# Retimed step schedule for the layer-0 batch chores (samples, row reads, windows, first-edge moves, turns) and a later slot for the layer-0 mean on VectorE

A Trainium2 kernel in raw Bass, reviewed for correctness before it was run.

## The reference

~~~python
import numpy as np
import jax
import jax.numpy as jnp
def _softmax(x, axis=-1):
    return jax.nn.softmax(x, axis=axis)
def _gelu(x):
    return jax.nn.gelu(x, approximate=True)
def _silu(x):
    return jax.nn.silu(x)
def _sigmoid(x):
    return jax.nn.sigmoid(x)
def _layernorm(x, axis=-1, eps=1e-05):
    m = jnp.mean(x, axis=axis, keepdims=True)
    v = jnp.var(x, axis=axis, keepdims=True)
    return (x - m) / jnp.sqrt(v + eps)
def _scatter_add(tgt, idx, src, axis=0):
    return tgt.at[idx].add(src)
def _segment_sum(src, seg, n):
    return jax.ops.segment_sum(src, seg, n)
kernel_name = 'mk_gnn_preln_d1_gnn_r16_510f3c'
def setup_inputs(seed: int=0):
    np.random.seed(seed)
    _w = jnp.asarray
    def _rec_inputs():
        import jax
        import jax.numpy as jnp
        _gk = jax.random.key(seed)
        x = -0.000202 + 1 * jax.random.normal(jax.random.fold_in(_gk, 1), (6250, 128), jnp.float32)
        _s = jax.random.randint(jax.random.fold_in(_gk, 2), (100000,), 0, 6250, jnp.int32)
        _d = jax.random.randint(jax.random.fold_in(_gk, 3), (100000,), 0, 6250, jnp.int32)
        _loop = jnp.arange(6250, dtype=jnp.int32)
        src = jnp.concatenate([_s, _d, _loop])
        dst = jnp.concatenate([_d, _s, _loop])
        _o = jnp.argsort(dst, stable=True)
        src = src[_o]
        dst = dst[_o]
        return (x, src, dst)
    x, src, dst = _rec_inputs()
    def _L0_gnn_setup():
        import jax, jax.numpy as jnp
        import numpy as np
        N = 3125
        E = 50000
        IN_C, HID_C, OUT_C = (128, 256, 128)
        EPS = 1e-05
        def _lin_params(key, out_f, in_f, bias=True):
            kw, kb = jax.random.split(key)
            bound = 1.0 / np.sqrt(in_f)
            W = jax.random.uniform(kw, (out_f, in_f), jnp.float32, -bound, bound)
            if bias:
                b = jax.random.uniform(kb, (out_f,), jnp.float32, -bound, bound)
                return (W, b)
            return (W, None)
        def _mean_agg(x, src, dst, n):
            msg_sum = jax.ops.segment_sum(x[src], dst, num_segments=n)
            cnt = jax.ops.segment_sum(jnp.ones((src.shape[0], 1), x.dtype), dst, num_segments=n)
            return msg_sum / jnp.maximum(cnt, 1.0)
        def _sage_conv(x, src, dst, Wl, bl, Wr):
            agg = _mean_agg(x, src, dst, x.shape[0])
            out = agg @ Wl.T + bl + x @ Wr.T
            return out
        def _batch_norm(x, gamma, beta):
            mu = jnp.mean(x, axis=0)
            var = jnp.mean(jnp.square(x - mu), axis=0)
            return (x - mu) * jax.lax.rsqrt(var + EPS) * gamma + beta
        key = jax.random.key(seed)
        ks = jax.random.split(key, 12)
        x = jax.random.normal(ks[0], (N, IN_C), jnp.float32)
        edge_index = jax.random.randint(ks[1], (2, E), 0, N, dtype=jnp.int64)
        Wl0, bl0 = _lin_params(ks[2], HID_C, IN_C)
        Wr0, _ = _lin_params(ks[3], HID_C, IN_C, bias=False)
        Wl1, bl1 = _lin_params(ks[4], HID_C, HID_C)
        Wr1, _ = _lin_params(ks[5], HID_C, HID_C, bias=False)
        Wl2, bl2 = _lin_params(ks[6], OUT_C, HID_C)
        Wr2, _ = _lin_params(ks[7], OUT_C, HID_C, bias=False)
        gamma0 = jnp.ones((HID_C,), jnp.float32)
        beta0 = jnp.zeros((HID_C,), jnp.float32)
        gamma1 = jnp.ones((HID_C,), jnp.float32)
        beta1 = jnp.zeros((HID_C,), jnp.float32)
        return {'x': x, 'edge_index': edge_index, 'Wl0': Wl0, 'bl0': bl0, 'Wr0': Wr0, 'gamma0': gamma0, 'beta0': beta0, 'Wl1': Wl1, 'bl1': bl1, 'Wr1': Wr1, 'gamma1': gamma1, 'beta1': beta1, 'Wl2': Wl2, 'bl2': bl2, 'Wr2': Wr2}
    _L0_gnn_all = _L0_gnn_setup()
    _L0_gnn_in = {k: v for k, v in _L0_gnn_all.items() if k in ('Wl0', 'bl0', 'Wr0', 'gamma0', 'beta0', 'Wl1', 'bl1', 'Wr1', 'gamma1', 'beta1', 'Wl2', 'bl2', 'Wr2')}
    del _L0_gnn_all
    return {'x': x, 'src': src, 'dst': dst, 'L0_gnn_Wl0': _L0_gnn_in['Wl0'], 'L0_gnn_bl0': _L0_gnn_in['bl0'], 'L0_gnn_Wr0': _L0_gnn_in['Wr0'], 'L0_gnn_gamma0': _L0_gnn_in['gamma0'], 'L0_gnn_beta0': _L0_gnn_in['beta0'], 'L0_gnn_Wl1': _L0_gnn_in['Wl1'], 'L0_gnn_bl1': _L0_gnn_in['bl1'], 'L0_gnn_Wr1': _L0_gnn_in['Wr1'], 'L0_gnn_gamma1': _L0_gnn_in['gamma1'], 'L0_gnn_beta1': _L0_gnn_in['beta1'], 'L0_gnn_Wl2': _L0_gnn_in['Wl2'], 'L0_gnn_bl2': _L0_gnn_in['bl2'], 'L0_gnn_Wr2': _L0_gnn_in['Wr2']}
def reference(x, src, dst, L0_gnn_Wl0, L0_gnn_bl0, L0_gnn_Wr0, L0_gnn_gamma0, L0_gnn_beta0, L0_gnn_Wl1, L0_gnn_bl1, L0_gnn_Wr1, L0_gnn_gamma1, L0_gnn_beta1, L0_gnn_Wl2, L0_gnn_bl2, L0_gnn_Wr2):
    import jax
    import jax.numpy as jnp
    def _L0_gnn_ref(x, edge_index, Wl0, bl0, Wr0, gamma0, beta0, Wl1, bl1, Wr1, gamma1, beta1, Wl2, bl2, Wr2):
        import jax, jax.numpy as jnp
        import numpy as np
        N = 3125
        E = 50000
        IN_C, HID_C, OUT_C = (128, 256, 128)
        EPS = 1e-05
        def _lin_params(key, out_f, in_f, bias=True):
            kw, kb = jax.random.split(key)
            bound = 1.0 / np.sqrt(in_f)
            W = jax.random.uniform(kw, (out_f, in_f), jnp.float32, -bound, bound)
            if bias:
                b = jax.random.uniform(kb, (out_f,), jnp.float32, -bound, bound)
                return (W, b)
            return (W, None)
        def _mean_agg(x, src, dst, n):
            msg_sum = jax.ops.segment_sum(x[src], dst, num_segments=n)
            cnt = jax.ops.segment_sum(jnp.ones((src.shape[0], 1), x.dtype), dst, num_segments=n)
            return msg_sum / jnp.maximum(cnt, 1.0)
        def _sage_conv(x, src, dst, Wl, bl, Wr):
            agg = _mean_agg(x, src, dst, x.shape[0])
            out = agg @ Wl.T + bl + x @ Wr.T
            return out
        def _batch_norm(x, gamma, beta):
            mu = jnp.mean(x, axis=0)
            var = jnp.mean(jnp.square(x - mu), axis=0)
            return (x - mu) * jax.lax.rsqrt(var + EPS) * gamma + beta
        src, dst = (edge_index[0], edge_index[1])
        h = _sage_conv(x, src, dst, Wl0, bl0, Wr0)
        h = jax.nn.relu(_batch_norm(h, gamma0, beta0))
        h = _sage_conv(h, src, dst, Wl1, bl1, Wr1)
        h = jax.nn.relu(_batch_norm(h, gamma1, beta1))
        h = _sage_conv(h, src, dst, Wl2, bl2, Wr2)
        return jax.nn.log_softmax(h, axis=-1)
    edge_index = jnp.stack([src, dst])
    h = jnp.maximum(_layernorm(x, axis=-1), 0.0)
    x = x + _L0_gnn_ref(h, edge_index, L0_gnn_Wl0, L0_gnn_bl0, L0_gnn_Wr0, L0_gnn_gamma0, L0_gnn_beta0, L0_gnn_Wl1, L0_gnn_bl1, L0_gnn_Wr1, L0_gnn_gamma1, L0_gnn_beta1, L0_gnn_Wl2, L0_gnn_bl2, L0_gnn_Wr2)
    return x
_drawn_inputs = setup_inputs
def setup_inputs(seed=0):
    import zlib
    import numpy as np
    out = dict(_drawn_inputs(seed))
    spreads = {'L0_gnn_gamma0': (1.0, 0.6),
     'L0_gnn_beta0': (0.0, 0.8),
     'L0_gnn_gamma1': (1.0, 0.6),
     'L0_gnn_beta1': (0.0, 0.8)}
    factors = {'L0_gnn_Wl0': 3.239,
     'L0_gnn_bl0': 8.0,
     'L0_gnn_Wl1': 3.851,
     'L0_gnn_bl1': 8.0,
     'L0_gnn_bl2': 8.0}
    for name, (base, spread) in spreads.items():
        noise = np.random.default_rng([zlib.crc32(name.encode()), seed]).standard_normal(out[name].shape)
        drawn = base * np.exp(spread * noise) if base else spread * noise
        out[name] = jnp.asarray(drawn.astype(out[name].dtype))
    for name, factor in factors.items():
        out[name] = (out[name] * factor).astype(out[name].dtype)
    return out
~~~

## The kernel before

This version passed the check below.

Parts that the change does not touch are left out, as marked.

~~~python
from contextlib import ExitStack
import concourse.bass as bass
from concourse import mybir
from concourse.alu_op_type import AluOpType as ALU
F32 = mybir.dt.float32
F16 = mybir.dt.float16
I32 = mybir.dt.int32
U32 = mybir.dt.uint32
ACT = mybir.ActivationFunctionType
AX = mybir.AxisListType
P = 128
GD = 2
BD = 250
GPB = BD // GD
HE = 64
GPS = 10
NST = -(-GPB // GPS)
NCELL = 3
EPS = 1e-5
S0 = 1024.0
GPH = 20
NHOT = 4
NBT = 4
NTAB = 8
NG1 = 4
NG2 = 2
WIN = 31
WT = (9, 9, 9, 10)
WE = 1280
RPG = 9
NGOT = 2
NEAR = 3
class Tally:
    def __init__(self):
        self.n = 0
    def up(self):
        self.n += 1
        return self.n
def gnn_program(nc, n_edges, x, pairs, dst_rows, samples, const_f, iota_h, WlT, WrT, vecs, out):
    N, F0 = x.shape
    E = n_edges
    EP = pairs.shape[0] * pairs.shape[1]
    R = dst_rows.shape[0]
    NA = -(-N // P)
    LAST = N - P * (NA - 1)
    NB = N // BD
    NT = -(-E // P)
    FULL = NA - 1
    assert N % BD == 0 and GPS * NA <= 512 and NT * P <= EP and NB >= NG1 + 4
    flat_pairs = pairs.rearrange("r c two -> (r c) two")
    pe, dve, act, pool, sp = nc.tensor, nc.vector, nc.scalar, nc.gpsimd, nc.sync
    batches = [(0, 1)]
    while batches[-1][1] < NB:
        batches.append((batches[-1][1], min(NB, batches[-1][1] + NBT)))
    batch_of = {c: q for q, (c0, c1) in enumerate(batches) for c in range(c0, c1)}
    def slot_uses(q, k):
        return sum(c1 - c0 > k for c0, c1 in batches[:q + 1])
    chores = {}
    for k, c in enumerate(range(*batches[1])):
        chores[5 + k] = ("shift", 1, c)
        chores[12 + k] = ("turn", 1, c)
    chores.update({3: ("ends", 1, 0), 9: ("tile", 1, 0), 10: ("place", 1, 0), 11: ("table", 1, 0)})
    for q in range(1, len(batches)):
        t0 = NST * batches[q][0]
        scans, rows, reads = ((11, 12, 14, 15), 18, (24, 25, 27, 28)) if q == 1 else ((3, 5, 8, 10), 14, (17, 19, 22, 24))
        chores[t0 + 9] = ("count", q, 0)
        if q + 1 < len(batches):
            for k, c in enumerate(range(*batches[q + 1])):
                chores[t0 + scans[k]] = ("sample", q + 1, c)
                chores[t0 + reads[k]] = ("row", q + 1, c)
                chores[t0 + 38 + k] = ("shift", q + 1, c)
                chores[t0 + (48, 49, 50, 54)[k]] = ("turn", q + 1, c)
            chores.update({t0 + rows: ("rows", q + 1, 0), t0 + 30: ("windows", q + 1, 0), t0 + 31: ("firsts", q + 1, 0),
                           t0 + 34: ("ends", q + 1, 0), t0 + 42: ("tile", q + 1, 0), t0 + 43: ("place", q + 1, 0),
                           t0 + 47: ("table", q + 1, 0)})
    chores[2] = ("firsts", 1, 0)
    turn_step = {c: t for t, (what, _, c) in chores.items() if what == "turn"}
    quarters = [(NA * k // 4, NA * (k + 1) // 4) for k in range(4)]
    quarter_from = {a0: k for k, (a0, _) in enumerate(quarters)}
    SPH = GPH // GPS
    NHB = -(-NST // SPH)
    groups = [(a0, min(4, FULL - a0), P) for a0 in range(0, FULL, 4)] + [(FULL, 1, LAST)]
    NG = len(groups)
    group_of = {a: g for g, (a0, n, _) in enumerate(groups) for a in range(a0, a0 + n)}
    vec_groups = [g for g in range(NG - 1) if g % 3 == 2]
    act_groups = [g for g in range(NG) if g not in vec_groups]
    ln_at = {(4 + g) if 4 + g < NST else NST + (4 + g - NST): g for g in range(NG)}
    xcuts = [FULL * k // 4 for k in range(4)] + [NA]
    x_parts = [[(a0, a1, r) for a0, a1, r in ((xcuts[k], min(xcuts[k + 1], FULL), P), (FULL, xcuts[k + 1], LAST))
                if a0 < a1] for k in range(4)]
    def step_groups(i):
        return min(GPS, GPB - GPS * i)
    def hot_of(t):
        return NHB * (t // NST) + t % NST // SPH
    def last_step(h):
        return NST * (h // NHB) + min(NST, SPH * (h % NHB) + SPH) - 1
    loose = list(range(NB - 2 - NG1, NB - 2))
    gathered = [[], loose, loose[0:NG2]]
    W = 8 * len(loose)
    wins = [[2 * loose.index(b) + h for b in gathered[layer] for h in range(2)] for layer in range(3)]
    gbase = [0, 0, len(wins[1])]
    rounds = [[(n, k, t) for n, k in enumerate(wins[layer]) for t in range(RPG)] for layer in range(3)]
    rbase = [0, 0, len(rounds[1])]
    rowf = [0, 512, 256]
    def tiles_of(t):
        return [(t, j) for j in range(4)] + ([(t + 1, 3)] if t == RPG - 1 else [])
    landed = {}
    n = [0] * NGOT
    for layer in (1, 2):
        for r, (_, _, t) in enumerate(rounds[layer]):
            n[r % NGOT] += 16 * len(tiles_of(t))
            landed[layer, r] = n[r % NGOT]
    orders = [list(range(NB))] + [[c for c in o if c not in gathered[layer]]
                                  for layer, o in ((1, list(range(NB))[::-1]), (2, list(range(NB))))]
    visits = [(layer, c) for layer in range(3) for c in orders[layer]]
    vbase = [0, NB, NB + len(orders[1])]
    visit_of = [{c: vbase[layer] + j for j, c in enumerate(orders[layer])} for layer in range(3)]
    slot_of = [{c: c % 2 for c in orders[0]}]
    for layer in (1, 2):
        first = slot_of[-1][orders[layer][0]]
        slot_of.append({c: (first + j) % 2 for j, c in enumerate(orders[layer])})
        assert all(slot_of[layer][c] == slot_of[layer - 1][c] for c in orders[layer][0:2])
    ring_in = {}
    for s in range(2):
        n = 0
        for layer in (1, 2):
            for j, c in enumerate(orders[layer]):
                if slot_of[layer][c] == s:
                    n += j >= 2
                    ring_in[layer, c] = 16 * n
    sweeps = [[], [], []]
    for layer in (1, 2):
        D = len(orders[layer])
        alone = D % 2 or 2 * (layer == 1)
        sweeps[layer] = [[j, j + 1] for j in range(0, D - alone, 2)] + [[j] for j in range(D - alone, D)]
    sweep_of = [{j: u for u, js in enumerate(k) for j in js} for k in sweeps]
    sbase = [0, 0, len(sweeps[1])]
    def swept(layer, u):
        return NB + sbase[layer] + u + 1
    def places(layer, u):
        js = sweeps[layer][u]
        t0 = NA * (js[0] - 2)
        if len(js) == 2:
            return [(t0 + 2 * a + part, a, (part,)) for a in range(NA) for part in range(2)]
        return [(t0 + a, a, (0, 1)) for a in range(NA)]
    dense_lin = [{}, {}, {}]
    for layer, a0 in ((1, NA // 4), (2, NA // 4)):
        o = orders[layer]
        for u, js in enumerate(sweeps[layer][1:]):
            for k, j in enumerate(sweeps[layer][u]):
                dense_lin[layer][NA * (js[0] - 2) + a0 + k * (NA if len(js) == 2 else NA // 4)] = [o[j]]
    dense_lin[1][NA * (len(orders[1]) - 3) + NA - 8] = [orders[1][-1]]
    dense_lin[2][NA * (len(orders[2]) - 3) + NA - 8] = [orders[2][-1]]
    begin = [0, NA - NA // 4, 2 * NA]
    ends_at = [0, NA * (len(orders[1]) - 2) - 12, NA * (len(orders[2]) - 2) - 40]
    take, fold, turn_at, lin_at, hot_at = ([{} for _ in range(3)] for _ in range(5))
    for layer in (1, 2):
        nh = len(rounds[layer]) + 2
        work = [0]
        for t in range(begin[layer], ends_at[layer]):
            work.append(work[-1] + 1 + 4 * len(dense_lin[layer].get(t, [])))
        at = [begin[layer] + min(k for k in range(len(work)) if work[k] * nh >= work[-1] * h) for h in range(nh)]
        assert len(set(at)) == nh
        for r in range(len(rounds[layer])):
            take[layer].setdefault(at[r], []).append(r)
        for n, k in enumerate(wins[layer]):
            e = RPG * (n + 1)
            fold[layer].setdefault(at[e - 1] + NEAR, []).append(n)
            turn_at[layer].setdefault(at[e], []).append(n)
# ... lines 170 to 182 left out
    made0[NB, 5] = NB - 2
    firsts_steps = [t for t, (what, _, _) in chores.items() if what == "firsts"]
    def made_before(t):
        return sum(NST * c + i < t for c, i in made0)
# ... lines 187 to 192 left out
    TG = NST * (NB - 2)
    npair = -(-NA // 2)
    nquad = -(-NA // 4)
    with ExitStack() as ctx:
        def sb(name, shape, dt=F32):
            return ctx.enter_context(nc.sbuf_tensor(name, shape, dt))
        def sem(name):
            return ctx.enter_context(nc.semaphore(name))
        C_dram = nc.dram_tensor("c_blocks", [NB, P, NA * BD], F16).ap()
        rc_dram = nc.dram_tensor("rc_row", [N], F32).ap()
        cells = [ctx.enter_context(nc.psum_tensor(f"cells{k}", [P, 2, 512], F32)) for k in range(NCELL)]
        bank = [cells[k][:, j, :] for k in range(NCELL) for j in range(2)] + \
            [ctx.enter_context(nc.psum_tensor(f"bank{i}", [P, 512], F32))[:, :] for i in (6, 7)]
        Z = sb("Z", [P, 2, NA * P])
# ... lines 207 to 232 left out
        last_i = sb("last_i", [P, NB], U32)
        firsts = sb("firsts", [P, NB])
        cut = sb("cut", [P, GD + 1])
        epsc = sb("epsc", [P, 1])
# ... lines 237 to 259 left out
        X = Z[:, 1, :].rearrange("p (a f) -> p a f", a=NA)
        HOT = GPH * (NA + P)
# ... lines 262 to 334 left out
        tables = [None] + [nc.dram_tensor(f"table{k}", [N, rowf[k]], F16).ap() for k in (1, 2)]
# ... lines 336 to 360 left out
        def sync_layer0():
# ... lines 362 to 375 left out
            for c in range(NB + 1):
                if c >= 1:
                    rcb_load(c - 1)
                for t in range(NST * c, NST * (c + 1)):
                    what, q, _ = chores.get(t, ("", 0, 0))
                    if what == "count":
                        counts_store(q)
# ... lines 383 to 394 left out
        def pool_rows(q):
            c0, c1 = batches[q]
            pool.wait_ge(v_row, q + 1)
            for c in range(c0, c1):
                k = c - c0
                if q > 0 and slot_uses(q - 1, k):
                    pool.wait_ge(a_inrow, batches[max(p for p in range(q) if batches[p][1] - batches[p][0] > k)][0]
                                 + k + 1)
# ... lines 403 to 434 left out
        def pool_round(layer, r):
# ... lines 436 to 438 left out
            elif r == 0:
                pool.wait_ge(d_table[layer], table_dmas)
            for i, (tile, j) in enumerate(tiles_of(t)):
                o = 40 * k + 4 * tile + j
                pool.indirect_dma_start(
                    out=got[layer][:, 5 * (r % NGOT) + i, :], out_offset=None, in_=tables[layer],
                    in_offset=bass.IndirectOffsetOnAxis(ap=src_i[:, o:o + 1], axis=0)).then_inc(d_got[r % NGOT], 16)
        def pool_layer0():
# ... lines 447 to 460 left out
            for t in range(NST * NB):
                what, q, _ = chores.get(t, ("", 0, 0))
                if what == "rows":
                    pool_rows(q)
                elif what == "windows":
                    pool_windows(q)
                elif what == "ends":
                    pool_ends(q)
                elif what == "place" and q > 1:
                    pool_place(q)
                if t in ln_at and ln_at[t] in act_groups:
                    pool_lo(ln_at[t])
                if t == TG - 20:
# ... lines 474 to 547 left out
        def act_layer0():
# ... lines 549 to 553 left out
            for c in range(NB + 1):
                for i in range(NST):
                    t = NST * c + i
                    if c < NB:
                        n = step_groups(i)
                        act.wait_ge(t_cells, 2 * t + 2)
                        if i == 0 and c >= 2:
                            act.wait_ge(t_agg, c - 1)
                            act.wait_ge(d_store[c % 2], 16 * (c // 2))
# ... lines 563 to 565 left out
                    if b is not None:
# ... lines 567 to 570 left out
                        for m in range(2):
                            act.activation(Z[:, m, BD * b:BD * b + BD], bank[MISC0][:, BD * m:BD * m + BD], ACT.Identity,
                                           bias=bias[0][:, m:m + 1]).then_inc(a_z, 1)
                    what, q, b = chores.get(t, ("", 0, 0))
                    if what == "sample":
                        act_sample(b)
                    elif what == "row":
                        act_row(q, b)
                    elif what == "turn":
                        act_turn(q, b)
                    if t == 1:
# ... lines 582 to 604 left out
                    elif t in (TG + 8, TG + 11):
                        act_group_count((t - TG - 8) // 3)
                    if t in ln_at and ln_at[t] in act_groups:
                        act_relu(ln_at[t])
                    if 1 <= c <= NG and i == 6:
                        a0, n, r = groups[c - 1]
                        w = (n - 1) * P + r
# ... lines 612 to 646 left out
        def dve_windows(q, own):
# ... lines 648 to 651 left out
            dve.scalar_tensor_tensor(first_i[:, c0:c1], row_i[:, c0:c1], 256.0, off[:, c0:c1],
                                     ALU.mult, ALU.add).then_inc(v_first, 1)
            dve.scalar_tensor_tensor(firsts[:, c0:c1], row_i[:, c0:c1], 256.0, off[:, c0:c1],
                                     ALU.mult, ALU.add).then_inc(v_firsts, 1)
        def dve_ends(q):
# ... lines 657 to 753 left out
        def dve_hot(c, i):
# ... lines 755 to 762 left out
            for v, o, w in ((1, hot_src(h), P), (0, hot_pos(h), NA)):
                place = tab[:, c % NTAB, v, g0:g0 + 2 * q].rearrange("p (q t) -> p q t", t=2)
                ins = dve.tensor_tensor(o[:, 0:q, :, :], iota2[:, 0:w, :].unsqueeze(1).to_broadcast((P, q, w, 2)),
                                        place.unsqueeze(2).to_broadcast((P, q, w, 2)), ALU.is_equal)
            ins.then_inc(v_hot, 1)
        def dve_mean(v, banks, scale, sums_no, col=0):
# ... lines 769 to 812 left out
        def spread_words(layer, i):
            F = wl[layer].shape[2]
            if layer == 2 and i < 2:
                return gsum[:, F * i:F * i + F].bitcast(I32)
            o = F * (0, 1, 2, 3, 0, 1)[i] if layer == 1 else 512 + F * (i - 2)
# ... lines 818 to 823 left out
        def dve_spread(layer, own):
            F = wl[layer].shape[2]
            sums, low, high, inverse = (spread_words(layer, i) for i in range(2, 6))
            dve.wait_ge(t_sums, layer)
            dve.tensor_scalar(sums.bitcast(F32), bank[MISC0][:, 0:F], 2.0 ** 15 * 1.01, 1e-30,
                              ALU.mult, ALU.max).then_inc(v_own, 1)
            dve.wait_ge(v_own, own.up())
            dve.tensor_scalar(low, sums, 0x7F800000, None, ALU.bitwise_and).then_inc(v_own, 1)
            dve.wait_ge(v_own, own.up())
            dve.tensor_scalar(high, low, -1.0, float(268 << 23), ALU.mult, ALU.add).then_inc(v_own, 1)
            dve.wait_ge(v_own, own.up())
            for k in range(2):
                dve.tensor_tensor(wl[layer][:, k, :], wl[layer][:, k, :], high.bitcast(F32),
                                  ALU.mult).then_inc(v_own, 1)
                dve.wait_ge(v_own, own.up())
            dve.tensor_scalar(inverse.bitcast(F32), low.bitcast(F32), 2.0 ** -14, None, ALU.mult).then_inc(v_sums, 1)
        def dve_stats(layer, b):
            if layer == 0:
                dve.wait_ge(a_z, 2 * (b + 1))
            else:
                dve.wait_ge(v_z1, lins[1].index(b) + 1)
            for m in range(2):
                dve.bn_stats(st[:, m, b, :], Z[:, m, BD * b:BD * b + BD]).then_inc(v_stats, 1)
        def dve_last_stats():
            b = NB - 1
            for m in range(2):
                dve.wait_ge(a_z, 2 * NB - 1 + m)
                dve.bn_stats(st[:, m, b, :], Z[:, m, BD * b:BD * b + BD]).then_inc(v_stats, 1)
                dve.wait_ge(v_stats, 2 * NB - 1 + m)
                dve.bn_aggr(mv[:, m, :], st[:, m, 0:NB, :]).then_inc(v_aggr, 1)
        def dve_bases(own):
            dve.wait_ge(d_const, 16)
            dve.tensor_scalar(base_i[:, 0:1], thr[:, 0:1], 1.0 / GD, None, ALU.mult).then_inc(v_own, 1)
            dve.wait_ge(v_own, own.up())
            dve.tensor_scalar(base_i[:, 1:2], base_i[:, 0:1], 2, None, ALU.logical_shift_right).then_inc(v_own, 1)
            dve.wait_ge(v_own, own.up())
            dve.scalar_tensor_tensor(base[:, 0:1], base_i[:, 1:2], -4.0, base_i[:, 0:1], ALU.mult, ALU.add).then_inc(v_own, 1)
            dve.wait_ge(v_own, own.up())
            dve.tensor_scalar(base[:, 1:2], base[:, 0:1], float(WIN), float(BD * loose[0]),
                              ALU.mult, ALU.add).then_inc(v_own, 1)
            own.up()
            dve.tensor_scalar(base[:, 5:6], base[:, 0:1], 2.5, WIN - 0.5, ALU.is_ge, ALU.add).then_inc(v_own, 1)
            own.up()
            dve.tensor_scalar(base[:, 6:7], base[:, 0:1], 2.5, -60000.0, ALU.is_ge, ALU.mult).then_inc(v_own, 1)
            dve.wait_ge(v_own, own.up())
            dve.scalar_tensor_tensor(base[:, 2:3], base_i[:, 1:2], BD / 2.0, base[:, 1:2], ALU.mult, ALU.add).then_inc(v_own, 1)
            dve.wait_ge(v_own, own.up())
            dve.tensor_scalar(base[:, 3:4], base[:, 2:3], -1.0, None, ALU.mult).then_inc(v_own, 1)
            own.up()
            dve.tensor_scalar(base[:, 4:5], base[:, 2:3], -0.5, None, ALU.add).then_inc(v_own, 1)
            dve.wait_ge(v_own, own.up())
            dve.tensor_scalar(base[:, 6:7], base[:, 6:7], 30000.0, None, ALU.add).then_inc(v_own, 1)
            own.up()
            dve.memset(gt[:, :], 0.0).then_inc(v_base, 1)
        def dve_group_tables():
            for i, (b, out) in enumerate(((7, src_i), (2, loc))):
                dve.wait_ge(t_gtab, i + 1)
                dve.tensor_copy(out[:, :].rearrange("p (k t j) -> p t k j", t=10, j=4),
                                bank[b][:, 0:10 * W].rearrange("p (t k j) -> p t k j", t=10, j=4)).then_inc(v_src, 1)
        def dve_group_hot(layer, n):
            k = wins[layer][n]
            dve.wait_ge(v_src, 2)
            if gbase[layer] + n >= 2:
                dve.wait_ge(t_round, RPG * (gbase[layer] + n - 1))
            at = loc[:, 40 * k:40 * k + 40].rearrange("p (q t) -> p q t", t=2)
            dve.tensor_tensor(ghot(layer, n), iota2[:, 0:32, :].unsqueeze(1).to_broadcast((P, 20, 32, 2)),
                              at.unsqueeze(2).to_broadcast((P, 20, 32, 2)), ALU.is_equal).then_inc(v_ghot, 1)
        def dve_group_mean(layer, n, own):
            k = wins[layer][n]
            F = rowf[layer] // 2
            b = bank[sum_bank[layer]]
            mean = gsum[:, 0:F]
            dve.wait_ge(d_rcg, 64)
            dve.wait_ge(t_round, RPG * (gbase[layer] + n + 1))
            if gbase[layer] + n:
                dve.wait_ge(t_gturn, gbase[layer] + n)
            dve.tensor_scalar(mean, b[:, 0:F], rcg[:, k:k + 1], None, ALU.mult).then_inc(v_own, 1)
            dve.wait_ge(v_own, own.up())
            dve.scalar_tensor_tensor(mean, b[:, F:2 * F], rcg[:, k:k + 1], mean, ALU.mult, ALU.add).then_inc(v_gsum, 1)
        dve_own = Tally()
        def dve_layer0():
            own = dve_own
            dve_bases(own)
            dve_rows(0, own)
            dve_lnstats(0, own)
            dve_windows(0, own)
            dve_rows(1, own)
            dve_ends(0)
            dve_lnstats(1, own)
            dve_shift(0, 0)
            dve_tile(0)
            dve_place(0)
            dve_table(0, own)
            for c in range(NB + 1):
                for i in range(NST):
                    t = NST * c + i
                    if c < NB and i % SPH == 0:
                        dve_hot(c, i)
                    if c >= 2 and i == 2:
                        dve_mean(c - 2, [AGG0], 1.0 / S0, c - 1)
                    if t == 0:
                        dve_lnstats(2, own)
                    elif t == 2:
                        dve_windows(1, own)
                        dve_lnstats(3, own)
                        dve_lnscales(own, 1)
                    elif t == 4:
                        dve_count(0, own)
                    elif t == 6:
                        dve.wait_ge(d_w, 16 * 7)
                        dve.tensor_scalar(wr[0][:, :, :], wr[0][:, :, :], 1.0 / S0, None, ALU.mult).then_inc(v_wr0, 1)
                    if t in ln_at and ln_at[t] in vec_groups:
                        dve_norm(ln_at[t])
                    what, q, b = chores.get(t, ("", 0, 0))
                    if what == "rows":
                        dve_rows(q, own)
                    elif what == "windows":
                        dve_windows(q, own)
                    elif what == "ends":
                        dve_ends(q)
                    elif what == "shift":
                        dve_shift(q, b)
                    elif what == "tile":
                        dve_tile(q)
                    elif what == "place" and q <= 1:
                        dve_place(q)
                    elif what == "table":
                        dve_table(q, own)
                    elif what == "count":
                        dve_count(q, own)
                    b = made0.get((c, i - (8 if c < NB else 4)))
                    if b is not None:
                        dve_stats(0, b)
                    if c == NB and i == 2:
                        heads = [c0 for c0, _ in batches]
                        dve.wait_ge(v_count, len(batches))
                        dve.tensor_copy(tot[:, NB:NB + 1], tot[:, 0:1]).then_inc(v_own, 1)
                        dve.wait_ge(v_own, own.up())
                        for c0 in heads[1:-1]:
                            dve.tensor_tensor(tot[:, NB:NB + 1], tot[:, NB:NB + 1], tot[:, c0:c0 + 1],
                                              ALU.add).then_inc(v_own, 1)
                            dve.wait_ge(v_own, own.up())
                        dve.tensor_tensor(tot[:, NB:NB + 1], tot[:, NB:NB + 1], tot[:, heads[-1]:heads[-1] + 1],
                                          ALU.add).then_inc(v_own, 1)
                        own.up()
                        parts_at = [batches[q][0] + 1 for q in range(len(batches)) if loose_part(q)]
                        dve.tensor_scalar(tot[:, NB + 1:NB + 2], tot[:, parts_at[0]:parts_at[0] + 1], -1.0, None,
                                          ALU.mult).then_inc(v_own, 1)
                        dve.wait_ge(v_own, own.up())
                        for k in parts_at[1:-1]:
                            dve.tensor_tensor(tot[:, NB + 1:NB + 2], tot[:, NB + 1:NB + 2], tot[:, k:k + 1],
                                              ALU.subtract).then_inc(v_own, 1)
                            dve.wait_ge(v_own, own.up())
                        dve.tensor_tensor(tot[:, NB + 1:NB + 2], tot[:, NB + 1:NB + 2],
                                          tot[:, parts_at[-1]:parts_at[-1] + 1], ALU.subtract).then_inc(v_tot, 1)
                    if (c, i) == (NB - 5, 4):
                        dve_norms(0, own)
                    elif (c, i) == (NB - 5, 10):
                        dve_absolute(1, own)
                    elif (c, i) == (NB - 4, 3):
                        dve_norms(1, own)
                    elif (c, i) == (NB - 4, 8):
                        dve_absolute(2, own)
                    elif (c, i) == (NB - 3, 9):
                        dve_spread(1, own)
                    elif (c, i) == (NB - 2, 9):
                        dve_spread(2, own)
                    elif (c, i) == (NB - 1, 9):
                        dve.wait_ge(t_isp, 1)
                        for m in range(2):
                            dve.tensor_copy(isp1[:, m:m + 1], bank[MISC0][:, 256 + P * m:256 + P * m + 1]).then_inc(v_isp, 1)
                    elif (c, i) == (NB, 4):
                        dve.wait_ge(t_isp, 2)
                        dve.tensor_copy(isp[:, :], bank[MISC0][:, P:P + 1]).then_inc(v_isp, 1)
            dve_mean(NB - 1, [AGG0], 1.0 / S0, NB)
            dve.wait_ge(t_tot, 1)
            dve.tensor_scalar(cut[:, 0:1], bank[5][:, 0:1], float(E), None, ALU.is_equal).then_inc(v_own, 1)
            dve.wait_ge(v_own, own.up())
            dve.scalar_tensor_tensor(flag[:, :], bank[5][:, 1:2], 0.0, cut[:, 0:1], ALU.is_equal, ALU.mult).then_inc(v_flag, 1)
            dve_last_stats()
        def pe_bank_read(t):
            pe.wait_ge(a_tab, turned_before(t))
            pe.wait_ge(v_last, moved_before(t))
            if made_before(t):
                pe.wait_ge(a_z, 2 * made_before(t))
            if h0_before(t):
                pe.wait_ge(a_h0, h0_before(t))
        def pe_turn(q, c):
            k = c - batches[q][0]
            pe.wait_ge(v_table, q + 1)
            if c:
                pe_bank_read(turn_step[c])
            else:
                pe.wait_ge(v_last, 1)
            pe.transpose(bank[MISC0][:, 0:P], wrk[:, 1, k, :], ident)
            pe.transpose(bank[MISC0][:, P:2 * P], wrk[:, 2, k, :], ident).then_inc(t_turn, 1)
        def pe_ends(q, t):
            c0, c1 = batches[q]
            pe.wait_ge(v_firsts, q + 1)
            if q:
                pe_bank_read(t)
            pe.matmul(bank[MISC0][0:P - 1, 2 * P:2 * P + c1 - c0], ident[:, 1:P], firsts[:, c0:c1],
                      start=True, stop=True).then_inc(t_ends, 1)
        def pe_cells(c, i):
# ... lines 1028 to 1058 left out
        def pe_round(layer, r):
# ... lines 1060 to 1066 left out
            g = ghot(layer, n)
            for i, (tile, j) in enumerate(tiles_of(t)):
                ins = pe.matmul(b[32 * j:32 * j + 32, 0:rowf[layer]], g[:, 2 * tile + j // 2, :, j % 2],
                                got[layer][:, 5 * (r % NGOT) + i, :], start=(tile == 0), stop=(tile == WT[j] - 1))
            ins.then_inc(t_round, 1)
        def pe_group_turn(layer, n):
# ... lines 1073 to 1078 left out
        def pe_sizes(layer):
            F = wl[layer].shape[2]
# ... lines 1081 to 1084 left out
        def pe_inverse(layer):
            F = wl[layer].shape[2]
# ... lines 1087 to 1103 left out
        def pe_layer0():
# ... lines 1105 to 1107 left out
            for c in range(NB + 1):
                work = [(a, part) for a in range(NA) for part in range(2)]
                done = 0
                for i in range(NST):
# ... lines 1112 to 1115 left out
                    if b is not None:
# ... lines 1117 to 1123 left out
                        pe_linear0(b)
                    what, q, b = chores.get(t, ("", 0, 0))
                    if what == "turn":
                        pe_turn(q, b)
                    elif what == "firsts":
                        pe_ends(q, t)
                    if c >= 1:
# ... lines 1131 to 1140 left out
                        if i == NST - 1:
                            ins.then_inc(t_agg, 1)
                    if 1 <= c <= NG and i == 6:
                        a0, n, r = groups[c - 1]
                        parts_here(pe, c - 1)
# ... lines 1146 to 1170 left out
        def general():
# ... lines 1172 to 1178 left out
            table = [nc.dram_tensor(f"rows{k}", [N, w], F32).ap() for k, w in enumerate((P, 2 * P, 2 * P))]
            rows = parts[:, :].bitcast(F32).rearrange("p (a f) -> p a f", a=NA)
            nin = 1 + sum(len(k) for k in x_parts) + 6
            nk = [1, 2, 2]
# ... lines 1183 to 1196 left out
            def sync_general():
# ... lines 1198 to 1206 left out
                for layer in range(3):
# ... lines 1208 to 1211 left out
                    for a0, a1, r in ((0, FULL, P), (FULL, NA, LAST)):
                        src = X[0:r, a0:a1, :] if layer == 0 else rows[0:r, a0:a1, :]
                        sp.dma_start(table[layer][a0 * P:a0 * P + (a1 - a0) * r, :]
                                     .rearrange("(a p) f -> p a f", p=r), src).then_inc(g_tab, 16)
                sp.wait_ge(g_tab, 16 * 6)
                for a0, a1, r in ((0, FULL, P), (FULL, NA, LAST)):
                    sp.dma_start(rows[0:r, a0:a1, 0:P], x[a0 * P:a0 * P + (a1 - a0) * r, :]
                                 .rearrange("(a p) f -> p a f", p=r)).then_inc(g_in, 16)
                for a in range(NA):
# ... lines 1221 to 1241 left out
            def dve_general():
# ... lines 1243 to 1293 left out
                for a in range(NA):
# ... lines 1295 to 1304 left out
                    dve.scalar_tensor_tensor(dd[0:r, a % 4, 0, :], dd[0:r, a % 4, 0, :], sm[0:r, 2, a:a + 1],
                                             rows[0:r, a, 0:P], ALU.subtract, ALU.add).then_inc(g_fin, 1)
            def act_general():
                quiet(act)
                act.wait_ge(g_var, NA)
                act.activation(rsx[:, 1, :], gen_m[:, :, 1], ACT.Sqrt, bias=epsc[:, 0:1]).then_inc(g_std, 1)
                for layer in range(3):
# ... lines 1312 to 1324 left out
                    for a in range(NA):
# ... lines 1326 to 1329 left out
                        else:
                            act.copy(rows[0:r, a, :], bank[0][0:r, 0:256]).then_inc(g_row, 1)
                    for c in range(NB):
                        act.wait_ge(g_lin, NB * layer + c + 1)
# ... lines 1334 to 1420 left out
        def pe_sums(layer, u, view, a, part, halves=(0, 1)):
            r = P if a < FULL else LAST
            js = sweeps[layer][u]
            for m, b in enumerate(agg_banks(layer, u)):
# ... lines 1425 to 1430 left out
                else:
                    ins = pe.matmul(bank[b][:, 0:BD], lhs, blk[slot_of[layer][orders[layer][js[0]]]][0:r, a, :],
                                    start=(a, part) == (0, 0), stop=(a, part) == (FULL, 1))
            if part == 1 and a + 1 in quarter_from and halves != (0,):
                ins.then_inc(t_part, 1)
            elif part == 1 and a == FULL:
                ins.then_inc(t_agg if halves != (0,) else t_half, 1)
        def bn_vector(layer, own):
# ... lines 1439 to 1609 left out
        def pe_layer1():
# ... lines 1611 to 1625 left out
            for u in range(1, len(sweeps[1])):
                pe.wait_ge(v_mean, vbase[1] + sweeps[1][u - 1][0])
                for t, a, summed in places(1, u):
                    if u == len(sweeps[1]) - 1:
                        for m, a2, part in halved[4 * a:4 * a + 4]:
                            if (m, part) == (0, 0) and a2 in quarter_from:
                                quarter_here(1, u, quarter_from[a2])
                            pe_sums(1, u, wide, a2, part, (m,))
                    else:
                        if a in quarter_from and summed[0] == 0:
                            quarter_here(1, u, quarter_from[a])
                        for part in summed:
# ... lines 1638 to 1659 left out
        while a0 < NA:
            n = min(2, NA - a0)
            if a0 + n == NA and n == 2 and LAST < P:
                n = 1
            r = P if a0 + n < NA else LAST
# ... lines 1665 to 1670 left out
        fin_at = {}
        ends = {}
        u = 0
        for j in range(2, D2):
            ends[j] = []
            for p in fin_places[j]:
                made = sum(len(products(2, t)) for t in range(p - 5))
                fin_at[p] = []
                while u < len(units) and units[u][3] <= min(made, NB - 1):
                    fin_at[p].append(u)
                    u += 1
                ends[j] += fin_at[p]
        ends[D2] = list(range(u, len(units)))
        unit_acts = [sum(k[1] for k in units[:i + 1]) for i in range(len(units))]
        def out_store(u):
# ... lines 1686 to 1689 left out
        def sync_layer2():
# ... lines 1691 to 1696 left out
            for u in range(len(sweeps[2])):
                after = sweeps[2][u + 1] if u + 1 < len(sweeps[2]) else []
                for k in range(4):
                    for j in after:
                        block_load(2, j, k)
                    if u and k == 1 and len(sweeps[2][u]) == 2:
                        for i in ends[sweeps[2][u][0]]:
                            out_store(i)
                for j in after:
                    rcb_load(v + j)
                if u:
                    for i in ends[sweeps[2][u][-1]]:
                        out_store(i)
            for i in ends[D2]:
                out_store(i)
            for s in range(4):
# ... lines 1713 to 1725 left out
        def act_layer2():
# ... lines 1727 to 1741 left out
            for t in range(NA * (D2 - 2)):
                for n in turn_at[2].get(t - 1, []):
                    act_gmean(2, n, isp[:, 0:1])
                act_logs(fin_at.get(t - 2, []))
            act_logs(ends[D2])
        def dve_add(b):
            i = lins[2].index(b)
# ... lines 1749 to 1784 left out
        def dve_layer2():
# ... lines 1786 to 1802 left out
            dve_add(lins[2][-1])
            dve_finals(ends[D2], own)
        def pe_linear2(b):
            i = lins[2].index(b)
# ... lines 1807 to 1821 left out
        def pe_layer2():
# ... lines 1823 to 1832 left out
            for u in range(1, len(sweeps[2])):
                pe.wait_ge(v_mean, vbase[2] + sweeps[2][u - 1][0])
                for t, a, summed in places(2, u):
                    if a in quarter_from and summed[0] == 0:
                        quarter_here(2, u, quarter_from[a])
                    for part in summed:
# ... lines 1839 to 1847 left out
                    pe_finals(fin_at.get(t, []))
            pe_finals(ends[D2])
        for eng in (pe, dve, act, pool, sp):
            eng.wait_ge(v_flag, 1)
# ... lines 1852 to 1865 left out
def kernel(**inputs):
# ... lines 1867 to 1873 left out
    N = x.shape[0]
    E = src.shape[0]
    R = -(-E // 256)
    EP = (R + 1) * 256
    pad = 2 * N + 1000
    NA = -(-N // 128)
    NB = N // BD
# ... lines 1881 to 1906 left out
    ap = {k: nc.dram_tensor(f"in_{k}_dram", v.shape, _mybir.dt.from_np(v.dtype), kind="ExternalInput").ap()
          for k, v in arrays.items()}
    out = nc.dram_tensor("out_0_dram", x.shape, _mybir.dt.from_np(x.dtype), kind="ExternalOutput").ap()
# ... lines 1910 to 1914 left out
~~~

## The change

During layer 0 the kernel prepares the next batch of four destination blocks while it builds and aggregates the current one. Each preparation chore has a step number in the `chores` table, which all engines consult. The change respaces the samples, row reads, windows, firsts, ends and turns so that no engine receives several chores close together. It also moves the per-block mean from step 2 to step 4, except in the last trip, so that VectorE can feed one-hot tiles to TensorE first.

~~~diff
--- before.py
+++ after.py
@@ -61,18 +61,18 @@
         chores[12 + k] = ("turn", 1, c)
     chores.update({3: ("ends", 1, 0), 9: ("tile", 1, 0), 10: ("place", 1, 0), 11: ("table", 1, 0)})
     for q in range(1, len(batches)):
         t0 = NST * batches[q][0]
-        scans, rows, reads = ((11, 12, 14, 15), 18, (24, 25, 27, 28)) if q == 1 else ((3, 5, 8, 10), 14, (17, 19, 22, 24))
+        scans, rows, reads = ((11, 12, 14, 15), 18, (24, 25, 27, 28)) if q == 1 else ((2, 4, 6, 8), 14, (19, 21, 23, 25))
         chores[t0 + 9] = ("count", q, 0)
         if q + 1 < len(batches):
             for k, c in enumerate(range(*batches[q + 1])):
                 chores[t0 + scans[k]] = ("sample", q + 1, c)
                 chores[t0 + reads[k]] = ("row", q + 1, c)
                 chores[t0 + 38 + k] = ("shift", q + 1, c)
-                chores[t0 + (48, 49, 50, 54)[k]] = ("turn", q + 1, c)
-            chores.update({t0 + rows: ("rows", q + 1, 0), t0 + 30: ("windows", q + 1, 0), t0 + 31: ("firsts", q + 1, 0),
-                           t0 + 34: ("ends", q + 1, 0), t0 + 42: ("tile", q + 1, 0), t0 + 43: ("place", q + 1, 0),
+                chores[t0 + (46, 48, 50, 54)[k]] = ("turn", q + 1, c)
+            chores.update({t0 + rows: ("rows", q + 1, 0), t0 + 29: ("windows", q + 1, 0), t0 + 30: ("firsts", q + 1, 0),
+                           t0 + 35: ("ends", q + 1, 0), t0 + 42: ("tile", q + 1, 0), t0 + 43: ("place", q + 1, 0),
                            t0 + 47: ("table", q + 1, 0)})
     chores[2] = ("firsts", 1, 0)
     turn_step = {c: t for t, (what, _, c) in chores.items() if what == "turn"}
     quarters = [(NA * k // 4, NA * (k + 1) // 4) for k in range(4)]
@@ -918,9 +918,9 @@
                 for i in range(NST):
                     t = NST * c + i
                     if c < NB and i % SPH == 0:
                         dve_hot(c, i)
-                    if c >= 2 and i == 2:
+                    if c >= 2 and i == (4 if c < NB else 2):
                         dve_mean(c - 2, [AGG0], 1.0 / S0, c - 1)
                     if t == 0:
                         dve_lnstats(2, own)
                     elif t == 2:
~~~

## The check

The check is the build for the chip, then a run in the instruction-level simulator with its race detector on. The run must end, and the outputs must be finite and agree with the reference within bounds. The ways it can end:

A. it passes
B. a data race: two accesses to the same memory (SBUF, PSUM or DRAM) that nothing orders, a PSUM bank conflict among them
C. a semaphore race: a wait that different increments can meet, or an increment or clear that is not ordered with a wait and can change what the wait sees
D. deadlock or hang: instructions wait on each other for ever, whether the build finds the cycle, the simulator stops, or the run times out
E. NaN or inf turns up in an output or on the way
F. wrong values: finite, but they differ from the reference by more than the check allows
G. a read of memory that was never written or still holds another tile's data, or an access out of bounds
H. the build refuses the kernel: no space, an operand or instruction that the hardware rules do not allow, or a check of the builder such as low-precision accumulation
I. the chip stops the program with an error

## The review, before the run

**Schedule arithmetic.** With GPB = 125 and GPS = 10, `NST` is 13. `NB` is 25, and the batches are (0,1), (1,5), (5,9), (9,13), (13,17), (17,21), (21,25). Consecutive `t0` values from q = 1 on are therefore 13, 65, 117, 169, 221, 273, which are 52 apart. Any offset of 52 or more in one batch lands in the next batch's range.

**Key collisions in `chores`.** The table is a plain dict with one chore per step, so a second assignment to a key replaces the first.
- The last turn stays at offset 54: `chores[t0 + (46, 48, 50, 54)[k]] = ("turn", q + 1, c)`. Offset 54 is offset 2 of the following batch.
- The new scans for q ≥ 2 are `(2, 4, 6, 8)`, so their first sample is also at offset 2. The old tuple started at 3 and left 2 free.
- For q = 1, step 13 + 54 = 67 is set to `("turn", 2, 8)`. For q = 2, step 65 + 2 = 67 becomes `("sample", 3, 9)`, and the turn is gone.
- The same happens at 119 (block 12), 171 (block 16) and 223 (block 20). Step 275 keeps block 24's turn, because q = 6 adds no samples.

No visible line asserts that keys are distinct.

**Consequence of a lost turn.** For the blocks after block 0, TensorE calls `pe_turn` and ScalarE calls `act_turn` only when `chores.get(t)` says `"turn"`. Both engines skip block 8 consistently, so nothing transposes or copies its places into `tab`, and `a_tab` misses an increment. Blocks 0 to 7 give eight turns.

At t = 104 (c = 8, i = 0), `dve_hot(8, 0)` reads `tab[:, c % NTAB, ...]`, slot 0. Its waits are not shown, but it must await block 8's turn, naturally the ninth increment.

The next turn is block 9's, at step 65 + 46 = 111. That turn waits with `pe.wait_ge(v_table, q + 1)` for batch 3's table, a VectorE chore at step 112. VectorE cannot pass 104, TensorE then starves for one-hot tiles, and ScalarE stops at `act.wait_ge(t_cells, 2 * t + 2)`. The engines synchronise only through semaphores (the Trainium skill's architecture overview), so nothing else can release them.

**Other suspicions.**
- The turn at offset 46 precedes the table at 47, so TensorE waits for a later VectorE step. `NHOT` = 4 with two steps per hot tile lets VectorE run about eight steps ahead. This is safe by itself.
- The mean at i = 4 now follows windows at offset 29 (i = 3). For q = 1 the last row read is at offset 28, step 41 = (3, 2), and ScalarE reaches it only after TensorE's cells of that step. If TensorE waits for `v_mean` at i = 0 or 1 of trip 3, that is a second cycle. The aggregation's start step is not shown. It would also be a hang.
- Firsts at 30 and ends at 35: `pe_ends` signals `t_ends`, and later users of `MISC0` wait on `v_last` through `pe_bank_read`. A TensorE wait at i = 6 for VectorE's step 9 fits within the hot-tile lead.
- Other offsets in a batch are 4, 6, 8, 9, 14, 19, 21, 23, 25, 29, 30, 35, 38 to 43, 46, 47, 48 and 50. They do not collide. The q = 1 set does not collide either.
- `AGG0`: the mean's expected aggregation count is still `c - 1`. It was met one trip earlier, so step 4 adds no shortage.
- The `own` tally is counted in emission order, so it follows the reordered chores.
- Shapes, dtypes, operands and numerics are unchanged.

**Least trusted place.** Step 67, where `chores` holds a sample in place of block 8's turn. If the hidden wait in `dve_hot` were derived from the surviving turns, block 8 would use block 0's table instead, giving wrong values or a race. A hidden assertion could stop the build.

A 2%, B 2%, C 1%, D 88%, E 0.5%, F 2%, G 1%, H 3%, I 0.5%.

Forecast: D

## The result

The version deadlocked.

~~~text
DeadlockException: Deadlock detected!
simulate(): machine quiescent with 39 timeline(s) still parked — deadlock:
  core 0 I-1963: parked on SemWait { wait: SyncWait { sync_type: semaphore, id: 194, ant_name: Some("a_inrow"), wait_mode: sem_ge_imm, wait_value: Some(9), wait_reg: None }, receive_overhead_ns: 7 }
  core 0 I-1965: parked on DeviceAcquire { device: Engine { engine: DVE, component: WAIT_STAGE }, role: OTHER, parts: DeviceParts { mask: 65535, mode: 0 } }
  core 0 I-1966: parked on DeviceAcquire { device: Engine { engine: DVE, component: WAIT_STAGE }, role: OTHER, parts: DeviceParts { mask: 65535, mode: 0 } }
  core 0 I-1969: parked on DeviceAcquire { device: Engine { engine: DVE, component: WAIT_STAGE }, role: OTHER, parts: DeviceParts { mask: 65535, mode: 0 } }
  core 0 I-287: parked on SemWait { wait: SyncWait { sync_type: semaphore, id: 153, ant_name: Some("v_first"), wait_mode: sem_ge_imm, wait_value: Some(3), wait_reg: None }, receive_overhead_ns: 8 }
  core 0 I-4418: parked on DeviceAcquire { device: Engine { engine: PE, component: WAIT_STAGE }, role: OTHER, parts: DeviceParts { mask: 65535, mode: 0 } }
  core 0 I-4418: parked on SemWait { wait: SyncWait { sync_type: semaphore, id: 168, ant_name: Some("v_mean"), wait_mode: sem_ge_imm, wait_value: Some(2), wait_reg: None }, receive_overhead_ns: 29 }
  core 0 I-4419: parked on DeviceAcquire { device: Engine { engine: PE, component: WAIT_STAGE }, role: OTHER, parts: DeviceParts { mask: 65535, mode: 0 } }
  core 0 I-4420: parked on DeviceAcquire { device: Engine { engine: PE, component: WAIT_STAGE }, role: OTHER, parts: DeviceParts { mask: 65535, mode: 0 } }
  core 0 I-4421: parked on DeviceAcquire { device: Engine { engine: PE, component: WAIT_STAGE }, role: OTHER, parts: DeviceParts { mask: 65535, mode: 0 } }
  core 0 I-4422: parked on DeviceAcquire { device: Engine { engine: PE, component: WAIT_STAGE }, role: OTHER, parts: DeviceParts { mask: 65535, mode: 0 } }
  core 0 I-4423: parked on DeviceAcquire { device: Engine { engine: PE, component: WAIT_STAGE }, role: OTHER, parts: DeviceParts { mask: 65535, mode: 0 } }
  core 0 I-4424: parked on DeviceAcquire { device: Engine { engine: PE, component: WAIT_STAGE }, role: OTHER, parts: DeviceParts { mask: 65535, mode: 0 } }
  core 0 I-4425: parked on DeviceAcquire { device: Engine { engine: PE, component: WAIT_STAGE }, role: OTHER, parts: DeviceParts { mask: 65535, mode: 0 } }
  core 0 I-4429: parked on DeviceAcquire { device: Engine { engine: PE, component: WAIT_STAGE }, role: O
~~~

## The repair

A later version passed the same check. Against the failing version:

~~~diff
--- before.py
+++ after.py
@@ -56,29 +56,30 @@
     def slot_uses(q, k):
         return sum(c1 - c0 > k for c0, c1 in batches[:q + 1])
     chores = {}
     for k, c in enumerate(range(*batches[1])):
         chores[5 + k] = ("shift", 1, c)
         chores[12 + k] = ("turn", 1, c)
     chores.update({3: ("ends", 1, 0), 9: ("tile", 1, 0), 10: ("place", 1, 0), 11: ("table", 1, 0)})
     for q in range(1, len(batches)):
         t0 = NST * batches[q][0]
-        scans, rows, reads = ((11, 12, 14, 15), 18, (24, 25, 27, 28)) if q == 1 else ((2, 4, 6, 8), 14, (19, 21, 23, 25))
+        scans, rows, reads, shift = ((11, 12, 14, 15), 18, (24, 25, 27, 28), 40) if q == 1 else \
+            ((2, 4, 6, 8), 14, (19, 21, 23, 25), 38)
         chores[t0 + 9] = ("count", q, 0)
         if q + 1 < len(batches):
             for k, c in enumerate(range(*batches[q + 1])):
                 chores[t0 + scans[k]] = ("sample", q + 1, c)
                 chores[t0 + reads[k]] = ("row", q + 1, c)
-                chores[t0 + 38 + k] = ("shift", q + 1, c)
-                chores[t0 + (46, 48, 50, 54)[k]] = ("turn", q + 1, c)
-            chores.update({t0 + rows: ("rows", q + 1, 0), t0 + 29: ("windows", q + 1, 0), t0 + 30: ("firsts", q + 1, 0),
-                           t0 + 35: ("ends", q + 1, 0), t0 + 42: ("tile", q + 1, 0), t0 + 43: ("place", q + 1, 0),
-                           t0 + 47: ("table", q + 1, 0)})
+                chores[t0 + shift + k] = ("shift", q + 1, c)
+                chores[t0 + (47, 49, 50, 55)[k]] = ("turn", q + 1, c)
+            chores.update({t0 + rows: ("rows", q + 1, 0), t0 + shift - 9: ("windows", q + 1, 0), t0 + shift - 7: ("firsts", q + 1, 0),
+                           t0 + shift - 3: ("ends", q + 1, 0), t0 + shift + 4: ("tile", q + 1, 0),
+                           t0 + shift + 5: ("place", q + 1, 0), t0 + 46: ("table", q + 1, 0)})
     chores[2] = ("firsts", 1, 0)
     turn_step = {c: t for t, (what, _, c) in chores.items() if what == "turn"}
     quarters = [(NA * k // 4, NA * (k + 1) // 4) for k in range(4)]
     quarter_from = {a0: k for k, (a0, _) in enumerate(quarters)}
     SPH = GPH // GPS
     NHB = -(-NST // SPH)
     groups = [(a0, min(4, FULL - a0), P) for a0 in range(0, FULL, 4)] + [(FULL, 1, LAST)]
     NG = len(groups)
     group_of = {a: g for g, (a0, n, _) in enumerate(groups) for a in range(a0, a0 + n)}
~~~

## Which parts matter

Each of these was run through the same check:

- only the part of the repair at lines 65 to 65 (from `scans, rows, reads = ((11, 12, 14, 15), 18, (24, 25, 27, 28)) if q == `) of the failing version: deadlocked, as before

## Why

**The fault.** Two edits together reverse the order of two VectorE calls in one trip. The mean moved to `if c >= 2 and i == (4 if c < NB else 2):`. The windows chore moved from `t0 + 30` to `t0 + 29: ("windows", q + 1, 0)`.

With `NST` = 13, q = 1 has `t0` = 13. Before the change, the mean of trip 3 stood at (3, 2), step 41, and windows for batch 2 at step 43, (3, 4). After it, windows stand at step 42, (3, 3), and the mean at step 43, (3, 4). The q = 1 row reads did not move, and the last one, for block 8, is at 13 + 28 = 41.

**The ring, each engine in code order.**
- VectorE reaches `dve_windows(2, ...)` at step 42 before `dve_mean(1, ...)` at step 43. The parked wait is `a_inrow` >= 9: nine rows, blocks 0 to 8. Its line is left out, but another waiter is parked on `v_first` >= 3, which the third `dve_windows` call supplies.
- ScalarE adds block 8's row in step 41, after `act.wait_ge(t_cells, 2 * t + 2)`, which is 84 there.
- TensorE is parked on `v_mean` >= 2, the mean of block 1. That is the wait expected in trip 3, before block 2's sums overwrite `AGG0`. The cells ScalarE needs must stand behind it.

So VectorE waits for ScalarE's row, ScalarE for TensorE's cells, and TensorE for a mean that VectorE has queued behind its own wait.

Neither move alone would reverse the pair. Windows at 42 with the mean at 41 keep the order. Both at step 43 also keep it, because `dve_mean` is issued before the chores of a step. Neither was run.

**What the repair does.** The mean stays at step 4. For q = 1 `shift` becomes 40, so `t0 + shift - 9` puts windows at step 44, (3, 5), behind the mean at 43. The mean frees TensorE, TensorE's cells free ScalarE, and block 8's row can then arrive even while VectorE waits for it. This cures the cycle; nothing is silenced.

For q >= 2 `shift` is 38 and windows remain at offset 29, one step before the mean. That is harmless: at q = 2 the last read is at 65 + 25 = 90, (6, 12), in the trip before the mean at (7, 4).

The line-65 part alone deadlocked as before. It only adds `shift` to the tuple, and without the lines that use it no step number changes. The later lines are the cure and need that definition.

**Other lines of the repair.** The turn offset 54 to 55 removes a separate fault. Step 13 + 54 = 67 equals 65 + 2, so the sample replaced block 8's turn in `chores`, and likewise at 119, 171 and 223. The run stopped around step 42, so this did not produce the message. What it would have done is not run. The table at 46 ahead of the first turn at 47 restores the old order of those two calls. The later firsts, ends, tile, place and remaining turns play no shown part in this deadlock.

**Not settled.** The tool text is cut off, and ScalarE's parked wait is not in it. TensorE's `v_mean` line in layer 0 is left out, so its exact step in trip 3 is inferred.

## On a chip

The chip would hang too, because the cycle is made of semaphore waits in three engines' instruction streams, and no timing satisfies them. This rests on the code and on the Trainium skill's page "Debugging Trainium Hangs", which lists an unsatisfiable set of semaphore waits as a cause of hangs.

## The review in hindsight

The letter was right, but the main argument named a different fault. The review put least trust in "Step 67, where `chores` holds a sample in place of block 8's turn." That collision is real arithmetic, yet the run never got there.

The ring that fired is in the second bullet of "Other suspicions", with correct numbers: windows at i = 3, the mean at i = 4, the last row at step 41 = (3, 2). It was left as "If TensorE waits for `v_mean` at i = 0 or 1 of trip 3, that is a second cycle." TensorE's wait is left out of the listing, so the condition could not be closed.

Two visible facts could have raised its rank. Step 42 precedes 67, so it would be the first failure. The old schedule had the mean at 41 and windows at 43, so the change reversed a pair that the passing version kept in order.

The line "`AGG0`: the mean's expected aggregation count is still `c - 1`" and its conclusion that "step 4 adds no shortage" are right as far as they go, but look only at what the mean waits for. Who waits on the moved call is a separate check, which the second bullet began.

## What to carry to other kernels

When a schedule is retimed, write out for each engine the old and new order of every call that waits and every call that signals, and look for reversed pairs. A signalling call moved behind a waiting call on the same engine deadlocks if the awaited work lies downstream of that signal. Work the numbers separately for special-cased iterations: here q = 1 kept its late reads while the windows and firsts after them moved earlier.
